# A change to a kernel

A Trainium2 kernel in raw Bass. Each change is traced through the code before it is run; then its result is given, and at the end why.

## The inputs

The reference program's inputs, by name, type and shape:

~~~text
L0_attn_x: float32 [4, 1024, 256]
L0_attn_w_qkv: float32 [6144, 256]
L0_attn_w_out: float32 [256, 2048]
L0_ffn_up_kernel: float32 [256, 1024]
L0_ffn_up_bias: float32 [1024]
L0_ffn_down_kernel: float32 [1024, 256]
L0_ffn_down_bias: float32 [256]
~~~

## The kernel

This version passes the check below. Parts that the changes do not touch are left out, as marked.

~~~python
import math
from contextlib import ExitStack
import numpy as np
import concourse.bass as bass
from concourse import mybir
F32 = mybir.dt.float32
F32R = mybir.dt.float32r
U32 = mybir.dt.uint32
ACT = mybir.ActivationFunctionType
ALU = mybir.AluOpType
AXX = mybir.AxisListType.X
BATCH, SEQ, DIM = 4, 1024, 256
HEADS, HEAD = 16, 128
FF = 1024
P = 128
TOK = BATCH * SEQ
TILES = TOK // P
BT = SEQ // P
# ... lines 19 to 21 left out
SCALE = 1.0 / math.sqrt(HEAD)
EPS = 1e-5
HALF = SEQ // 2
PAIRS = BATCH * HEADS // 2
PAIRS_PER_SEQ = HEADS // 2
CHUNK = 2 * P
QUARTERS = SEQ // CHUNK
SEQ_CHUNKS = HEADS * QUARTERS
PAIR_GROUPS = 12
QUAD = 32
QUADS = P // QUAD
CHUNK_MOVES = 2 * QUADS
WCOLS = 6 * HEAD
MX_COLS = 2 * DIM * FF // P
ROUNDS = PAIRS // 2
SEQ_ROUNDS = PAIRS_PER_SEQ // 2
# ... lines 38 to 44 stand in the diff
            return ctx.enter_context(nc.sbuf_tensor(name, shape, dt))
        def sem(name):
            return ctx.enter_context(nc.semaphore(name))
        def pb(name, shape):
            return ctx.enter_context(nc.psum_tensor(name, shape, F32))
        w_split = nc.dram_tensor("w_qkv_parts", [PAIRS_PER_SEQ, P, 2, CT, WCOLS], F32, kind="Internal").ap()
        wo_split = nc.dram_tensor("w_out_parts", [PAIRS_PER_SEQ, P, 2, 2, DIM], F32, kind="Internal").ap()
        ident = sb("ident", [P, P])
        cos = sb("cos", [P, SEQ])
        sin = sb("sin", [P, SEQ])
        seq_parts = sb("seq_parts", [P, BATCH, 2, CT, SEQ], F32R)
# ... lines 56 to 59 left out
        wo_raw = sb("wo_raw", [P, 2, DIM])
        wo_parts = sb("wo_parts", [P, 2, 2, DIM], F32R)
        wo_hi, wo_lo = wo_parts[:, :, 0], wo_parts[:, :, 1]
        qk_hi, qk_lo = seq_parts[:, 1], seq_parts[:, 2]
# ... lines 64 to 77 stand in the diff
        neg_max = sb("neg_max", [P, 16])
        row_sum = sb("row_sum", [P, 16])
        inv_sum = sb("inv_sum", [P, 16])
        ln_x = sb("ln_x", [P, LN_STEP, DIM])
        ln_xn = sb("ln_xn", [P, LN_STEP, DIM])
        ln_hi = sb("ln_hi", [P, CT, LN_STEP * P], F32R)
        ln_lo = sb("ln_lo", [P, CT, LN_STEP * P], F32R)
        ln_mean = sb("ln_mean", [P, BT])
# ... lines 86 to 89 left out
        ln_rstd = sb("ln_rstd", [P, BT])
# ... lines 91 to 107 left out
        slot_ps = pb("slot_ps", [P, 2, 512])
# ... lines 109 to 111 left out
        o_ps = pb("o_ps", [P, 512])
# ... lines 113 to 118 left out
        PARTS = {"qk0": slice(0, 256), "qk1": slice(256, 512), "v": slice(512, 768)}
# ... lines 120 to 132 left out
        rope_hi = sem("rope_hi")
        first_keys_pool = sem("first_keys_pool")
        first_qk_dve = sem("first_qk_dve")
        qk_ready = sem("qk_ready")
# ... lines 137 to 144 stand in the diff
        blocks_turned = sem("blocks_turned")
        keys_moved = [sem(f"keys_moved{n}") for n in range(4)]
        o_ready = sem("o_ready")
        o_hi_ready = sem("o_hi_ready")
        o_lo_ready = sem("o_lo_ready")
        inv_ready = sem("inv_ready")
        out_ready = sem("out_ready")
        y_added = sem("y_added")
        y_loaded = [sem(f"y_loaded{c}") for c in range(QUARTERS)]
# ... lines 154 to 159 stand in the diff
        ln_guess_ready = sem("ln_guess_ready")
        ln_xn_ready = sem("ln_xn_ready")
# ... lines 162 to 168 left out
        ln_link = sem("ln_link")
# ... lines 170 to 183 left out
        g_lo_ready = sem("g_lo_ready")
        down_ready = sem("down_ready")
# ... lines 186 to 207 stand in the diff
        def qk_number(part, n):
            return n + (4 if part == "qk1" else 0)
        def qk_slot(part, n):
            return (0 if part == "qk0" else 1), 1 - n // 2, n % 2
# ... lines 212 to 221 stand in the diff
            with eng.Fori(0, ROUNDS - 1) as i:
                for k in range(PEELED, PEELED + 16):
# ... lines 224 to 251 left out
        LN_COLS = slice(0, LN_STEP)
# ... lines 253 to 255 left out
        def _(sp):
# ... lines 257 to 280 left out
            def load_x(b):
                cols = bass.ds(b * SEQ, SEQ)
# ... lines 283 to 308 left out
            load_part(0, 0, "qk1", True)
# ... lines 310 to 313 left out
            for part in ("qk0", "v", "qk1"):
                store_part(0, part)
# ... lines 316 to 336 stand in the diff
                            load_y(b, n - 1)
                        if n < QUARTERS:
                            store_y(b - 1, n)
                    if k8 == 1:
                        if j == PAIRS_PER_SEQ - 1 and not last:
# ... lines 342 to 372 left out
                    if last_round and k == 10:
                        sp.dma_start(up_bias[:, :], d["up_bias"]).then_inc(bias_loaded, 16)
                        sp.dma_start(down_bias[:, :], d["down_bias"].to_broadcast([P, DIM])).then_inc(bias_loaded, 16)
# ... lines 376 to 383 left out
                                     d["mx"][:, MX_HALF:MX_COLS - MX_STEP]).then_inc(mx_w_loaded[1], 16)
                    if last_round and k == 15:
# ... lines 386 to 391 stand in the diff
            batch(BATCH - 1, False, True)
            def load_seq(b):
                for part in range(2):
                    sp.dma_start(seq_parts[:, b % 3, part].bitcast(F32),
                                 d["xnt"][part][:, :, b * SEQ:(b + 1) * SEQ]).then_inc(seq_loaded[b], 16)
# ... lines 397 to 417 left out
            for n in range(2):
# ... lines 419 to 444 stand in the diff
                m = qk_number(part, n)
                half = qk_slot(part, n)[2]
                cols = slice(half * HALF, (half + 1) * HALF)
                a, b = rope_a[:, m % 2, :], rope_b[:, m % 2, :]
                pool.wait_ge(rope_in, p * 8 + m + 1)
                nc.gpsimd.tensor_tensor(a, a, cos[:, cols], ALU.mult).then_inc(rope_mult, 1)
                nc.gpsimd.tensor_tensor(b, b, sin[:, cols], ALU.mult).then_inc(rope_mult, 1)
                pool.wait_ge(rope_mult, (p * 8 + m - FIRST_ROTATED) * 2 + 2)
                nc.gpsimd.tensor_tensor(a, a, b, ALU.add).then_inc(rope_sum, 1)
            def rotated_low(p, part, n):
                m = qk_number(part, n)
# ... lines 456 to 468 stand in the diff
                nc.gpsimd.tensor_tensor(w_lo[:, :, cols], w_raw[:, :, cols], w_hi[:, :, cols].bitcast(F32),
                                        ALU.subtract).then_inc(w_ready[part], 16)
            def wo_low(p, h):
                pool.wait_ge(wo_hi_ready[h], p + 1)
                nc.gpsimd.tensor_tensor(wo_lo[:, h, :], wo_raw[:, h, :], wo_hi[:, h, :].bitcast(F32),
                                        ALU.subtract).then_inc(wo_ready[h], 16)
# ... lines 475 to 483 left out
            w_low(0, "qk1")
            wo_low(0, 0)
            pool.wait_ge(const_loaded, 32)
            rotate(pool, nc.gpsimd, 0, "qk0", 1, "pool", 0).then_inc(first_keys_pool, 1)
            rotate(pool, nc.gpsimd, 0, "qk0", 3, "pool", 1).then_inc(qk_ready, 4)
            for n in range(2):
                rotate(pool, nc.gpsimd, 0, "qk1", n, "pool", n + 2).then_inc(qk_ready, 1)
            def step(i, k, first, last, splitting):
# ... lines 492 to 498 stand in the diff
                more_pairs = not (last and k >= 8)
                more = splitting and not (isinstance(p, int) and p + 1 >= PAIRS_PER_SEQ)
                if k8 == 0 and more:
                    w_low(p + 1, "qk0")
                if k8 == 2 and more:
                    w_low(p + 1, "v")
                if k8 == 3 and splitting:
                    wo_low(p, 1)
                if k8 == 4 and more:
                    w_low(p + 1, "qk1")
                if k8 == 6 and more:
# ... lines 510 to 544 stand in the diff
                for n in range(2):
                    pool.wait_ge(y_in_loaded[n], (b + 1) * 16)
                    for t in range(GT):
                        ins = nc.gpsimd.tensor_tensor(y_in[:, n, t], y_in[:, n, t], down_bias[:, :], ALU.add)
                    ins.then_inc(y_biased, 1)
        @block.scalar
        def _(act):
            def w_high(p, part, first=False):
                cols = PARTS[part]
# ... lines 554 to 564 left out
            def take_group(p, place, part, n, parity, bank, first=False):
                act.wait_ge(proj_ready, p * 12 + place + 1)
                if part == "v":
                    at = 2 * V_TILES[n]
                    rows = v_hi[:, parity, at:at + 2, :] if n in V_SPLIT else v_rows[:, parity, at - SPLIT:at - SPLIT + 2, :]
                    nc.scalar.activation(rows, bank.rearrange("p (a b) -> p a b", a=2), ACT.Copy).then_inc(v_ready, 1)
                    return
                m = qk_number(part, n)
                if first and m == 4:
                    act.wait_ge(first_qk_dve, 1)
                elif first and m == 5:
                    act.wait_ge(first_keys_pool, 1)
                elif not (first and m < 4):
                    act.wait_ge(qk_ready, p * 8 + m - 1)
                scale = SCALE if n // 2 == 1 else 1.0
                a, b = rope_slot(p, m)
                h = HEAD // 2
                nc.scalar.activation(a, bank, ACT.Copy, scale=scale)
                nc.scalar.activation(b[0:h], bank[h:P], ACT.Copy, scale=scale)
                nc.scalar.activation(b[h:P], bank[0:h], ACT.Copy, scale=scale).then_inc(rope_in, 1)
            def rotated_high(p, part, n):
# ... lines 586 to 593 stand in the diff
                act.wait_ge(max_ready, t + 1)
                col = k2 % 16
                nc.scalar.activation(probs[:, k2 % 4, :], s_ps[k2 % 2][:, :], ACT.Exp, bias=neg_max[:, col:col + 1],
                                     accum_out=row_sum[:, col:col + 1]).then_inc(probs_ready, 1)
            def probs_high(i, k):
                act.wait_ge(keys_moved[k % 4], chunk_moves(i, k))
                nc.scalar.activation(p_hi[:, k % 2], keys_first[:, k % 2, :, 0:SPLIT, :].bitcast(F32),
# ... lines 601 to 608 stand in the diff
                    if t >= LN_STEP:
# ... lines 610 to 615 stand in the diff
            w_high(0, "v", True)
            for n in range(4):
                act.wait_ge(first_turned, n + 1)
                c, cols = n % 2, slice((n // 2) * HALF, (n // 2 + 1) * HALF)
                nc.scalar.activation(x_hi[:, c, cols], s_ps[c][:, cols], ACT.Copy).then_inc(first_hi, 1)
            w_high(0, "qk1", True)
# ... lines 622 to 626 left out
            def step(i, k, first, last, splitting):
# ... lines 628 to 631 left out
                more_pairs = not (last and k >= 8)
                tail = last and k >= 16
# ... lines 634 to 639 left out
                if k % 8 == 4 and more:
                    w_high(p + 1, "qk1")
# ... lines 642 to 644 left out
                    high_out(c - 2, k % 2)
# ... lines 646 to 658 stand in the diff
                                         ACT.Copy).then_inc(ln_hi_ready, 1)
# ... lines 660 to 691 stand in the diff
                if not (first and f < 2):
                    act.wait_ge(g_lo_ready, g * FT + f - 1)
                nc.scalar.activation(g_full[:, f % 2, :], up_ps[f % 2], ACT.Gelu_apprx_tanh,
                                     bias=up_bias[:, f:f + 1]).then_inc(gelu_ready, 1)
            act.wait_ge(bias_loaded, 32)
            act.wait_ge(blocks_turned, TOK * HEADS // P)
# ... lines 698 to 703 left out
        def _(dve):
# ... lines 705 to 708 left out
            def turn(i, k, n, first):
                if n == 0 and not (first and k < 2):
                    dve.wait_ge(keys_moved[(k - 2) % 4], chunk_moves(i, k - 2))
# ... lines 712 to 721 stand in the diff
                nc.vector.reciprocal(inv_sum[:, at], row_sum[:, at]).then_inc(inv_ready, 1)
            def v_low(p, parity, n, bank):
                at = 2 * V_TILES[n]
# ... lines 725 to 734 stand in the diff
                dve.wait_ge(y_loaded[k % 4], (b + 1) * 16)
                for n in range(2):
                    col = (2 * k + n) % 16
                    rows = y[:, 2 * (k % 4) + n, :]
# ... lines 739 to 745 stand in the diff
                nc.vector.tensor_scalar(ln_mean[:, at], ln_mean[:, at], -1.0 / DIM, None, ALU.mult).then_inc(ln_mean_ready, 1)
            def variance(at, squares_before):
                dve.wait_ge(ln_sq_ready, squares_before + at.stop - at.start)
                nc.vector.tensor_scalar(ln_var[:, at], ln_sq[:, at], 1.0 / DIM, EPS, ALU.mult,
                                        ALU.add).then_inc(ln_var_ready, 1)
            def newton(n, at):
                dve.wait_ge(ln_guess_ready, n + 1)
                nc.vector.tensor_tensor(ln_step[:, at], ln_guess[:, at], ln_guess[:, at], ALU.mult).then_inc(ln_link, 1)
                dve.wait_ge(ln_link, n * LN_OWN + 1)
                nc.vector.tensor_tensor(ln_step[:, at], ln_step[:, at], ln_var[:, at], ALU.mult).then_inc(ln_link, 1)
# ... lines 756 to 759 left out
            def normalise(n, x, out, at):
                dve.wait_ge(ln_link, n * LN_OWN + 4)
                for t in range(at.start, at.stop):
                    last = nc.vector.tensor_scalar(out[:, t, :], x[:, t, :], ln_mean[:, t:t + 1], ln_rstd[:, t:t + 1],
                                                   ALU.add, ALU.mult)
                last.then_inc(ln_xn_ready, 1)
# ... lines 766 to 768 left out
            def quantise(i, part):
                def link(n, ins):
                    ins.then_inc(mx_link, 1)
                    dve.wait_ge(mx_link, i * MX_OWN + n)
                at_least = lambda mid: nc.vector.scalar_tensor_tensor(
                    mx_q[:, :], mx_abs[:, :], mid, mx_q[:, :], ALU.is_ge, ALU.add)
                if part == 0:
                    dve.wait_ge(mx_loaded, (i + 1) * 16)
                    link(1, nc.vector.tensor_scalar(mx_abs[:, :].bitcast(U32), mx_raw[:, :].bitcast(U32), 0x7FFFFFFF,
                                                    None, ALU.bitwise_and))
                    link(2, nc.vector.tensor_reduce(mx_amax[:, :], blocks(mx_abs), AXX, ALU.max))
                if part == 1:
# ... lines 781 to 806 stand in the diff
            xn_first = probs[:, 0:2, :].rearrange("p a (b c) -> p (a b) c", c=DIM)
            for h, at in enumerate(FIRST_HALVES):
                dve.wait_ge(y_loaded[2 * h], 16)
                dve.wait_ge(y_loaded[2 * h + 1], 16)
                mean(h, y, at)
            variance(FIRST_HALVES[0], 0)
            newton(0, FIRST_HALVES[0])
            variance(FIRST_HALVES[1], BT // 2)
# ... lines 815 to 817 left out
            for n in range(4):
                dve.wait_ge(first_hi, n + 1)
                c, cols = n % 2, slice((n // 2) * HALF, (n // 2 + 1) * HALF)
                nc.vector.tensor_tensor(x_lo[:, c, cols], s_ps[c][:, cols], x_hi[:, c, cols].bitcast(F32),
                                        ALU.subtract).then_inc(x_ready, 8)
            dve.wait_ge(const_loaded, 32)
            rotate(dve, nc.vector, 0, "qk0", 0, "dve", 0).then_inc(first_qk_dve, 1)
            rotate(dve, nc.vector, 0, "qk0", 2, "dve", 1).then_inc(first_qk_dve, 1)
            row_max(0, 0)
            row_max(1, 1)
# ... lines 828 to 844 stand in the diff
                if (k - 1, 1) == LN_SLOT:
                    dve.wait_ge(ln_hi_ready, i + 1)
                    nc.vector.tensor_tensor(ln_lo[:, :, :], slot_ps[:, 1].rearrange("p (a b) -> p a b", a=CT),
                                            ln_hi[:, :, :].bitcast(F32), ALU.subtract).then_inc(ln_lo_ready, 1)
                if not tail and not (last and k == 15):
                    row_max(t + 2, 2 * k + 2)
                if k == 2:
# ... lines 852 to 869 stand in the diff
                if not (first and f < 4):
# ... lines 871 to 873 left out
                nc.vector.tensor_tensor(g_lo[:, f % 4, :], g_full[:, f % 2, :], g_hi[:, f % 4, :].bitcast(F32),
                                        ALU.subtract).then_inc(g_lo_ready, 1)
# ... lines 876 to 899 left out
        def _(pe):
            def chain(out, terms, inc=None):
                for n, (w, m) in enumerate(terms):
                    ins = nc.tensor.matmul(out, w, m, start=(n == 0), stop=(n == len(terms) - 1))
                if inc is not None:
                    ins.then_inc(inc, 1)
            def project(part, n, bank):
# ... lines 907 to 919 left out
                cols, tok = slice(col, col + HEAD), slice(half * HALF, (half + 1) * HALF)
# ... lines 921 to 943 left out
            def scores(k2, p, tile_ready):
                head = (k2 // 8) % 2
# ... lines 946 to 949 left out
                for h in range(2):
                    keys = slice(h * HALF, (h + 1) * HALF)
                    k_hi, k_lo = qk_hi[:, head, 1, keys], qk_lo[:, head, 1, keys]
                    chain(s_ps[k2 % 2][:, keys], ((q_hi, k_hi), (q_hi, k_lo), (q_lo, k_hi)),
                          scores_ready if h == 1 else None)
            def values(i, k, first):
                c, p = i * 16 + k, i * 2 + k // 8
                pe.wait_ge(keys_moved[k % 4], chunk_moves(i, k))
# ... lines 958 to 976 stand in the diff
                last.then_inc(o_ready, 1)
            def output(c, k, p, first):
                head, slot = (k // 4) % 2, k % 2
                pe.wait_ge(o_lo_ready, c + 1)
                if not first:
                    pe.wait_ge(y_added, c)
                else:
                    pe.wait_ge(v_lo_ready, len(V_SPLIT))
                if k % 4 == 0:
                    pe.wait_ge(wo_ready[head], (p + 1) * 16)
# ... lines 987 to 993 left out
            def up(b, n, f):
# ... lines 995 to 1001 left out
                for m in range(2 * CT):
# ... lines 1003 to 1005 left out
                    ins = nc.tensor.matmul(up_ps[f % 2], up_w[:, block_at:block_at + P], seq_cols[:, at:at + HALF],
# ... lines 1007 to 1040 left out
            def step(i, k, first, last):
                c = i * 16 + k
                t = c * 2
                tail = last and k >= 16
# ... lines 1045 to 1050 left out
                def slot(n):
                    bank = slot_ps[:, n]
                    if (k, n) == LN_SLOT:
                        bank_free(i, k, n, first, last)
                        pe.wait_ge(ln_xn_ready, i + 3)
                        for m in range(CT * LN_STEP):
                            ins = nc.tensor.transpose(bank[:, m * P:(m + 1) * P],
# ... lines 1058 to 1060 left out
                    if (k, n) == MX_SLOT:
                        bank_free(i, k, n, first, last)
                        pe.wait_ge(mx_ready, i + 1)
                        for m in range(MX_STEP // P):
                            ins = nc.tensor.transpose(bank[:, m * P:(m + 1) * P], mx_q[:, m * P:(m + 1) * P], ident[:, :])
                        ins.then_inc(mx_turned_ready, 1)
                        return
                    g = group_at(k, n, last)
                    if not g:
                        return
# ... lines 1071 to 1077 stand in the diff
                        bank_free(i, k, n, first, last)
                    if num == 0:
                        pe.wait_ge(w_ready[part], (i * 2 + ahead + 1) * 16)
                    if place == 0 and ahead == 2:
                        pe.wait_ge(x_ready, ((i + 1) // 4 + 1) * 32)
                    project(part, num, bank)
                if tail:
# ... lines 1085 to 1134 left out
    cols = [w[0, :, 0], w[1, :, 0], w[0, :, 1], w[1, :, 1], w[2, :, 0], w[2, :, 1]]
# ... lines 1136 to 1149 left out
    ins = {n: nc.dram_tensor(f"in_{n}", a.shape, mybir.dt.from_np(a.dtype), kind="ExternalInput").ap() for n, a in arrays.items()}
# ... lines 1151 to 1154 left out
~~~

## The check

Each version is built for the chip and then run in the instruction-level simulator with its race detector on. The run must end, and the outputs must be finite and agree with the reference within bounds. A version can fail by a data race, a semaphore race, a deadlock, NaN or inf, wrong values, a read of memory that it has not written, or a refusal by the build. The simulator fills memory that was never written with NaN and refuses most reads of bytes that still belong to an earlier tile.

## Change 1, to the kernel above

~~~diff
--- before.py
+++ after.py
@@ -38,7 +38,7 @@
 MX_STEP = MX_COLS // ROUNDS
 LN_STEP = TILES // ROUNDS
 MX_HALF = MX_COLS // 2
-SPLIT = 2
+SPLIT = 4
 def layer(nc, d):
     with ExitStack() as ctx:
         def sb(name, shape, dt=F32):
@@ -64,14 +64,14 @@
         v_rows = sb("v_rows", [P, 2, BT - SPLIT, 2 * HEAD])
         v_hi = sb("v_hi", [P, 2, SPLIT, 2 * HEAD], F32R)
         p_hi = seq_parts[:, 3, 0].rearrange("p c s -> p (c s)")[:, 0:2 * SPLIT * CHUNK].rearrange(
-            "p (s a j q) -> p s a j q", s=2, a=QUADS, j=SPLIT)
+            "p (s a j q) -> p s a j q", s=2, a=2 * QUADS, j=SPLIT)
         v_lo = seq_parts[:, 3, 1].rearrange("p c s -> p (c s)")[:, 0:4 * SPLIT * HEAD].rearrange(
             "p (b j d) -> p b j d", b=2, j=SPLIT)
         rope_a = sb("rope_a", [P, 2, HALF])
         rope_b = sb("rope_b", [P, 2, HALF])
         probs = sb("probs", [P, 4, SEQ])
-        turned_blocks = sb("turned_blocks", [P, 2, QUADS, BT, 2, QUAD])
-        keys_first = sb("keys_first", [P, 2, QUADS, BT, 2 * QUAD], F32R)
+        turned_blocks = sb("turned_blocks", [P, 2, 2, QUADS, BT, QUAD])
+        keys_first = sb("keys_first", [P, 2, 2 * QUADS, BT, QUAD], F32R)
         o_hi = sb("o_hi", [P, 2, CHUNK], F32R)
         o_lo = sb("o_lo", [P, 2, CHUNK], F32R)
         y = sb("y", [P, BT, DIM])
@@ -137,8 +137,8 @@
         v_ready = sem("v_ready")
         v_lo_ready = sem("v_lo_ready")
         p_hi_ready = sem("p_hi_ready")
-        p_lo_pool = sem("p_lo_pool")
-        p_lo_dve = sem("p_lo_dve")
+        p_lo_front = sem("p_lo_front")
+        p_lo_back = sem("p_lo_back")
         scores_ready = sem("scores_ready")
         max_ready = sem("max_ready")
         probs_ready = sem("probs_ready")
@@ -154,6 +154,7 @@
         y_stored = sem("y_stored")
         ln_loaded = sem("ln_loaded")
         ln_sum_ready = sem("ln_sum_ready")
+        ln_centred = sem("ln_centred")
         ln_mean_ready = sem("ln_mean_ready")
         ln_sq_ready = sem("ln_sq_ready")
         ln_var_ready = sem("ln_var_ready")
@@ -186,22 +187,23 @@
         rows_ready = sem("rows_ready")
         out_stored = [sem(f"out_stored{n}") for n in range(2)]
         block = ctx.enter_context(nc.Block())
-        GROUPS = {(3, 0): (0, "qk0", 0), (3, 1): (1, "qk0", 1), (4, 0): (2, "qk0", 2), (4, 1): (3, "v", 0),
-                  (5, 0): (4, "qk0", 3), (6, 0): (5, "v", 1), (6, 1): (6, "v", 2), (7, 0): (7, "qk1", 0),
-                  (7, 1): (8, "qk1", 1), (0, 0): (9, "qk1", 2), (0, 1): (10, "v", 3), (1, 0): (11, "qk1", 3)}
+        GROUPS = {(2, 1): (0, "qk0", 0), (3, 1): (1, "qk0", 1), (4, 0): (2, "qk0", 2), (4, 1): (3, "v", 0),
+                  (5, 0): (4, "qk0", 3), (6, 0): (5, "v", 1), (6, 1): (6, "qk1", 0), (7, 0): (7, "v", 2),
+                  (7, 1): (8, "qk1", 1), (0, 0): (9, "qk1", 2), (0, 1): (10, "qk1", 3), (1, 0): (11, "v", 3)}
         FIRST_GROUPS = [(m, *g) for m, g in enumerate((("qk0", 0), ("qk0", 1), ("qk0", 2), ("qk0", 3), ("v", 0), ("v", 1),
                                                        ("v", 2), ("qk1", 0), ("qk1", 1)))]
         V_TILES = (1, 2, 0, 3)
         V_SPLIT = tuple(n for n in range(4) if V_TILES[n] < SPLIT // 2)
-        POOL_TILES, DVE_TILES = slice(0, 2), slice(2, SPLIT)
-        USED = {"qk0": 5, "v": 11, "qk1": 12}
+        FRONT, BACK = slice(0, 2), slice(2, SPLIT)
+        BACK_BY_DVE = (5, 6, 0, 1)
+        USED = {"qk0": 5, "v": 12, "qk1": 11}
         LN_SLOT, MX_SLOT = (5, 1), (13, 1)
-        MX_PARTS = {0: (0,), 5: (1,), 6: (2,), 7: (3,), 8: (4, 5), 9: (6,), 11: (7,)}
+        MX_PARTS = {0: (2,), 2: (3,), 3: (4,), 6: (5,), 7: (6, 7), 8: (8, 9), 10: (10,), 11: (11,), 12: (12,), 15: (0, 1)}
         def group_at(k, slot, last):
             g = GROUPS.get((k % 8, slot))
             if g is None:
                 return None
-            ahead = k // 8 + (1 if k % 8 >= 3 else 0)
+            ahead = k // 8 + (1 if k % 8 >= 2 else 0)
             if last and ahead > 1:
                 return None
             return (*g, ahead)
@@ -212,10 +214,6 @@
         PEELED = 4
         def chunk_moves(i, k):
             return (i * 4 + k // 4 + 1) * (CHUNK_MOVES * 16)
-        def as_queries(a):
-            return a.rearrange("p (t a q) -> p t a q", t=2, q=QUAD)
-        def as_quadrants(a):
-            return a.rearrange("p (a t q) -> p t a q", t=2, q=QUAD)
         def steps(eng, step):
             for k in range(PEELED):
                 step(0, k, True, False)
@@ -316,21 +314,20 @@
                 load_part(1, 1, part)
             store_wo(0, 0)
             load_wo(1, 1, 0)
-            def move_chunk(c, n, first):
-                slot = n % 2
-                sp.wait_ge(blocks_turned, c * 2 + 2)
-                if not (first and n < 2):
+            def move_tile(c, k, t):
+                slot = k % 2
+                sp.wait_ge(blocks_turned, c * 2 + t + 1)
+                if t == 0 and c >= 2:
                     sp.wait_ge(o_ready, c - 1)
                 for a in range(QUADS):
-                    for half in range(2):
-                        sp.dma_start(keys_first[half * (P // 2):(half + 1) * (P // 2), slot, a].rearrange("p j x -> p (j x)").bitcast(F32),
-                                     turned_blocks[a * QUAD:(a + 1) * QUAD, slot, 2 * half:2 * half + 2].rearrange(
-                                         "p b j t q -> p b (j t q)")).then_inc(keys_moved[n % 4], 16)
+                    sp.dma_start(keys_first[:, slot, t * QUADS + a].rearrange("p j q -> p (j q)").bitcast(F32),
+                                 turned_blocks[a * QUAD:(a + 1) * QUAD, slot, t].rearrange("p b j q -> p b (j q)")
+                                 ).then_inc(keys_moved[k % 4], 16)
             def batch(b, first, last):
                 for n in range(SEQ_CHUNKS):
                     p, j, k8 = b * PAIRS_PER_SEQ + n // 8, n // 8, n % 8
                     r, k = b * SEQ_ROUNDS + n // 16, n % 16
-                    move_chunk(b * SEQ_CHUNKS + n, n, first)
+                    move_tile(b * SEQ_CHUNKS + n, n, 1)
                     if not first:
                         if 1 <= n <= QUARTERS:
                             sp.wait_ge(y_stored, (b - 1) * (QUARTERS * 16) + 16 * n)
@@ -386,6 +383,9 @@
                         sp.wait_ge(mx_stored, ROUNDS * 16)
                         sp.dma_start(down_w[:, MX_HALF - MX_STEP:].bitcast(F32),
                                      d["mx"][:, MX_COLS - MX_STEP:]).then_inc(mx_w_loaded[1], 16)
+                    if not (last and n == SEQ_CHUNKS - 1):
+                        move_tile(b * SEQ_CHUNKS + n + 1, n + 1, 0)
+            move_tile(0, 0, 0)
             batch(0, True, False)
             for b in range(1, BATCH - 1):
                 batch(b, False, False)
@@ -419,26 +419,35 @@
                 sp.wait_ge(out_stored[n], 16 * (GROUPS_FF // 2))
         def rope_slot(p, m):
             if isinstance(p, int) and p == 0 and m in (2, 3):
-                first_rows = turned_blocks[:, 1].rearrange("p b j t q -> p (b j t q)")[:, (m - 2) * SEQ:(m - 1) * SEQ]
+                first_rows = turned_blocks[:, 1].rearrange("p t b j q -> p (t b j q)")[:, (m - 2) * SEQ:(m - 1) * SEQ]
                 return first_rows[:, 0:HALF], first_rows[:, HALF:SEQ]
             return rope_a[:, m % 2, :], rope_b[:, m % 2, :]
+        def by_remainder(a):
+            return a.rearrange("p (j k b) -> p j b k", k=QUAD, b=QUADS)
+        def as_remainders(a):
+            return a.rearrange("p (j b k) -> p j b k", k=QUAD, b=QUADS)
         def rotate(eng, engine, p, part, n, name, before):
             m = qk_number(part, n)
             head, kind, half = qk_slot(part, n)
             cols = slice(half * HALF, (half + 1) * HALF)
             a, b = rope_slot(p, m)
             hi, lo = qk_hi[:, head, kind, cols], qk_lo[:, head, kind, cols]
+            total, a_in, b_in = a, a, b
+            if kind == 1:
+                total, a_in, b_in = by_remainder(a), by_remainder(a), by_remainder(b)
+                hi, lo = as_remainders(hi), as_remainders(lo)
             own = rope_step[name]
             eng.wait_ge(rope_in, p * 8 + m + 1)
             engine.tensor_tensor(a, a, cos[:, cols], ALU.mult).then_inc(own, 1)
             engine.tensor_tensor(b, b, sin[:, cols], ALU.mult).then_inc(own, 1)
             eng.wait_ge(own, before * 4 + 2)
-            engine.tensor_tensor(hi, a, b, ALU.add).then_inc(own, 1)
+            engine.tensor_tensor(hi, a_in, b_in, ALU.add).then_inc(own, 1)
             eng.wait_ge(own, before * 4 + 3)
             engine.tensor_tensor(a, a, b, ALU.add).then_inc(own, 1)
             eng.wait_ge(own, before * 4 + 4)
-            return engine.tensor_tensor(lo, a, hi.bitcast(F32), ALU.subtract)
+            return engine.tensor_tensor(lo, total, hi.bitcast(F32), ALU.subtract)
         FIRST_ROTATED = 6
+        LN_OWN = 4
         @block.gpsimd
         def _(pool):
             def rotated_sum(p, part, n):
@@ -456,13 +465,20 @@
                 head, kind, half = qk_slot(part, n)
                 cols = slice(half * HALF, (half + 1) * HALF)
                 pool.wait_ge(rope_hi, p * 8 + m - FIRST_ROTATED + 1)
-                nc.gpsimd.tensor_tensor(qk_lo[:, head, kind, cols], rope_a[:, m % 2, :], qk_hi[:, head, kind, cols].bitcast(F32),
-                                        ALU.subtract).then_inc(qk_ready, 1)
-            def probs_low(c, slot):
+                total, hi, lo = rope_a[:, m % 2, :], qk_hi[:, head, kind, cols], qk_lo[:, head, kind, cols]
+                if kind == 1:
+                    total, hi, lo = by_remainder(total), as_remainders(hi), as_remainders(lo)
+                nc.gpsimd.tensor_tensor(lo, total, hi.bitcast(F32), ALU.subtract).then_inc(qk_ready, 1)
+            def probs_low(c, k):
+                slot = k % 2
                 pool.wait_ge(p_hi_ready, c + 1)
-                low = keys_first[:, slot, :, POOL_TILES, :]
-                nc.gpsimd.tensor_tensor(low, low.bitcast(F32), p_hi[:, slot, :, POOL_TILES, :].bitcast(F32),
-                                        ALU.subtract).then_inc(p_lo_pool, 1)
+                low = keys_first[:, slot, :, FRONT, :]
+                nc.gpsimd.tensor_tensor(low, low.bitcast(F32), p_hi[:, slot, :, FRONT, :].bitcast(F32),
+                                        ALU.subtract).then_inc(p_lo_front, 1)
+                if (k + 1) % 8 not in BACK_BY_DVE:
+                    low = keys_first[:, slot, :, BACK, :]
+                    nc.gpsimd.tensor_tensor(low, low.bitcast(F32), p_hi[:, slot, :, BACK, :].bitcast(F32),
+                                            ALU.subtract).then_inc(p_lo_back, 1)
             def w_low(p, part):
                 cols = PARTS[part]
                 pool.wait_ge(w_hi_ready[part], p + 1)
@@ -492,7 +508,7 @@
                 c = i * 16 + k
                 if k >= 16:
                     if k == 16:
-                        probs_low(c - 1, (k - 1) % 2)
+                        probs_low(c - 1, k - 1)
                     return
                 k8 = k % 8
                 p = i * 2 + k // 8
@@ -510,35 +526,48 @@
                     wo_low(p + 1, 0)
                 if k == 2:
                     guess(i + 2, LN_COLS)
+                if k8 == 0:
+                    if not first:
+                        rotated_low(p, "qk1", 0)
+                        probs_low(c - 1, k - 1)
+                        rotated_sum(p, "qk1", 1)
+                    rotated_sum(p, "qk1", 2)
                 if k8 == 1:
-                    rotated_sum(p, "qk1", 2)
                     if not first:
                         rotated_low(p, "qk1", 1)
-                if k8 == 5 and more_pairs:
-                    rotated_sum(p + 1, "qk0", 2)
-                    rotated_low(p + 1, "qk0", 1)
-                if not (first and k == 0):
-                    probs_low(c - 1, (k - 1) % 2)
-                if k8 == 0 and not first:
-                    rotated_low(p, "qk1", 0)
-                    rotated_sum(p, "qk1", 1)
-                if k8 == 1:
+                    probs_low(c - 1, k - 1)
                     rotated_low(p, "qk1", 2)
                     rotated_sum(p, "qk1", 3)
                 if k8 == 2:
                     rotated_low(p, "qk1", 3)
-                if k8 == 3 and more_pairs:
-                    rotated_sum(p + 1, "qk0", 0)
-                if k8 == 4 and more_pairs:
-                    rotated_low(p + 1, "qk0", 0)
-                    rotated_sum(p + 1, "qk0", 1)
-                if k8 == 5 and more_pairs:
-                    rotated_low(p + 1, "qk0", 2)
-                    rotated_sum(p + 1, "qk0", 3)
-                if k8 == 6 and more_pairs:
-                    rotated_low(p + 1, "qk0", 3)
-                if k8 == 7 and more_pairs:
-                    rotated_sum(p + 1, "qk1", 0)
+                    probs_low(c - 1, k - 1)
+                if k8 == 3:
+                    probs_low(c - 1, k - 1)
+                    if more_pairs:
+                        rotated_sum(p + 1, "qk0", 0)
+                if k8 == 4:
+                    if more_pairs:
+                        rotated_low(p + 1, "qk0", 0)
+                    probs_low(c - 1, k - 1)
+                    if more_pairs:
+                        rotated_sum(p + 1, "qk0", 1)
+                if k8 == 5:
+                    if more_pairs:
+                        rotated_low(p + 1, "qk0", 1)
+                    probs_low(c - 1, k - 1)
+                    if more_pairs:
+                        rotated_sum(p + 1, "qk0", 2)
+                if k8 == 6:
+                    if more_pairs:
+                        rotated_low(p + 1, "qk0", 2)
+                        rotated_sum(p + 1, "qk0", 3)
+                    probs_low(c - 1, k - 1)
+                    if more_pairs:
+                        rotated_low(p + 1, "qk0", 3)
+                if k8 == 7:
+                    probs_low(c - 1, k - 1)
+                    if more_pairs:
+                        rotated_sum(p + 1, "qk1", 0)
             steps_splitting(pool, step)
             pool.wait_ge(bias_loaded, 32)
             with pool.Fori(0, GROUPS_FF // 2) as b:
@@ -586,8 +615,10 @@
                 m = qk_number(part, n)
                 head, kind, half = qk_slot(part, n)
                 act.wait_ge(rope_sum, p * 8 + m - FIRST_ROTATED + 1)
-                nc.scalar.activation(qk_hi[:, head, kind, half * HALF:(half + 1) * HALF], rope_a[:, m % 2, :],
-                                     ACT.Copy).then_inc(rope_hi, 1)
+                total, hi = rope_a[:, m % 2, :], qk_hi[:, head, kind, half * HALF:(half + 1) * HALF]
+                if kind == 1:
+                    total, hi = by_remainder(total), as_remainders(hi)
+                nc.scalar.activation(hi, total, ACT.Copy).then_inc(rope_hi, 1)
             def exponentials(t, k2, first=False):
                 if not first:
                     act.wait_ge(blocks_turned, t - 3)
@@ -601,8 +632,7 @@
                                      ACT.Copy).then_inc(p_hi_ready, 1)
             def high_out(c, slot):
                 act.wait_ge(o_ready, c + 1)
-                nc.scalar.activation(as_queries(o_hi[:, slot, :]), as_quadrants(o_ps[:, 0:CHUNK]),
-                                     ACT.Copy).then_inc(o_hi_ready, 1)
+                nc.scalar.activation(o_hi[:, slot, :], o_ps[:, 0:CHUNK], ACT.Copy).then_inc(o_hi_ready, 1)
             def squares(n, x, at):
                 act.wait_ge(ln_mean_ready, n + 1)
                 for t in range(at.start, at.stop):
@@ -610,6 +640,21 @@
                         act.wait_ge(ln_sq_ready, t - LN_STEP + 1)
                     nc.scalar.activation(ln_xn[:, t % LN_STEP, :], x[:, t, :], ACT.Square, bias=ln_mean[:, t:t + 1],
                                          accum_out=ln_sq[:, t:t + 1]).then_inc(ln_sq_ready, 1)
+            def mean(n, loaded):
+                act.wait_ge(ln_loaded, loaded * 16)
+                for t in range(LN_STEP):
+                    ins = nc.scalar.activation(ln_xn[:, t, :], ln_x[:, t, :], ACT.Copy, scale=-1.0 / DIM,
+                                               accum_out=ln_mean[:, t:t + 1])
+                ins.then_inc(ln_mean_ready, 1)
+            def normalise(n):
+                act.wait_ge(ln_link, n * LN_OWN + 4)
+                act.wait_ge(ln_sq_ready, (n - 2) * LN_STEP + BT + LN_STEP)
+                for t in range(LN_STEP):
+                    nc.scalar.activation(ln_xn[:, t, :], ln_x[:, t, :], ACT.Identity, bias=ln_mean[:, t:t + 1]).then_inc(ln_centred, 1)
+                for t in range(LN_STEP):
+                    act.wait_ge(ln_centred, (n - 2) * LN_STEP + t + 1)
+                    ins = nc.scalar.activation(ln_xn[:, t, :], ln_xn[:, t, :], ACT.Identity, scale=ln_rstd[:, t:t + 1])
+                ins.then_inc(ln_xn_ready, 1)
             squares(0, y, FIRST_HALVES[0])
             squares(1, y, FIRST_HALVES[1])
             w_high(0, "qk0", True)
@@ -646,13 +691,11 @@
                 if k == 3 and not first:
                     act.wait_ge(ln_stored, i * 32)
                     act.wait_ge(mx_stored, i * 16)
+                def take(slot, g):
+                    take_group(i * 2 + g[3], *g[:3], g[3] % 2, slot_ps[:, slot])
                 g_before = None if tail or (first and k == 0) else group_at(k - 1, 1, last)
-                if g_before:
-                    take_group(i * 2 + g_before[3], *g_before[:3], g_before[3] % 2, slot_ps[:, 1])
-                if k % 8 == 5 and more_pairs:
-                    rotated_high(p + 1, "qk0", 1)
-                if k % 8 == 1 and not tail and not (first and k == 1):
-                    rotated_high(p, "qk1", 1)
+                if g_before and k % 8 != 1:
+                    take(1, g_before)
                 if (k - 1, 1) == LN_SLOT:
                     act.wait_ge(ln_turned, i + 1)
                     nc.scalar.activation(ln_hi[:, :, :], slot_ps[:, 1].rearrange("p (a b) -> p a b", a=CT),
@@ -660,32 +703,39 @@
                 if (k - 1, 1) == MX_SLOT:
                     act.wait_ge(mx_turned_ready, i + 1)
                     nc.scalar.activation(mx_turned[:, :], slot_ps[:, 1, 0:MX_STEP], ACT.Copy).then_inc(mx_copied, 1)
-                if tail and k == 16:
-                    probs_high(i, k - 1)
                 if not tail:
+                    if k == 1:
+                        mean(i + 2, i + 1)
                     if k == 2:
                         squares(i + 2, ln_x, LN_COLS)
-                    if k % 8 == 4 and more_pairs:
-                        rotated_high(p + 1, "qk0", 0)
+                    if k == 5:
+                        normalise(i + 2)
+                    if not (last and k == 15):
+                        exponentials(t + 2, 2 * k + 2, first and k == 0)
+                    if k % 8 == 1:
+                        rotated_high(p, "qk1", 2)
+                    if k % 8 == 2:
+                        rotated_high(p, "qk1", 3)
+                    g = group_at(k, 0, last)
+                    if g:
+                        take(0, g)
+                    if k % 8 == 1 and g_before:
+                        take(1, g_before)
                     if k % 8 == 6 and more_pairs:
                         rotated_high(p + 1, "qk0", 3)
-                    if k % 8 == 0 and not (first and k == 0):
-                        rotated_high(p, "qk1", 0)
-                    if k % 8 == 2:
-                        rotated_high(p, "qk1", 3)
-                    if not (first and k == 0):
-                        probs_high(i, k - 1)
                     if not (last and k == 15):
-                        exponentials(t + 2, 2 * k + 2, first and k == 0)
+                        exponentials(t + 3, 2 * k + 3, first and k == 0)
+                    if k % 8 == 3 and more_pairs:
+                        rotated_high(p + 1, "qk0", 0)
+                    if k % 8 == 4 and more_pairs:
+                        rotated_high(p + 1, "qk0", 1)
                     if k % 8 == 5 and more_pairs:
                         rotated_high(p + 1, "qk0", 2)
-                    if k % 8 == 1:
-                        rotated_high(p, "qk1", 2)
-                    g = group_at(k, 0, last)
-                    if g:
-                        take_group(i * 2 + g[3], *g[:3], g[3] % 2, slot_ps[:, 0])
-                    if not (last and k == 15):
-                        exponentials(t + 3, 2 * k + 3, first and k == 0)
+                    if k % 8 == 7 and more_pairs:
+                        rotated_high(p + 1, "qk1", 0)
+                    if k % 8 == 0 and not first:
+                        rotated_high(p, "qk1", 1)
+                    probs_high(i, k)
             steps_splitting(act, step)
             def gelu(g, f, first):
                 act.wait_ge(up_ready, g * FT + f + 1)
@@ -712,10 +762,9 @@
                 if n == 0 and first and k == 1:
                     dve.wait_ge(qk_ready, 4)
                 dve.wait_ge(probs_ready, (i * 16 + k) * 2 + n + 1)
-                for half in range(2):
-                    keys = probs[:, (2 * k + n) % 4, :].rearrange("p (j h q b) -> p h j b q", h=2, q=QUAD, b=2)[:, half]
-                    last = nc.vector.transpose(turned_blocks[:, k % 2, 2 * half:2 * half + 2, :, n, :].rearrange("p b j q -> p j b q"), keys)
-                last.then_inc(blocks_turned, 1)
+                nc.vector.transpose(turned_blocks[:, k % 2, n].rearrange("p b j q -> p j b q"),
+                                    probs[:, (2 * k + n) % 4, :].rearrange("p (j b q) -> p j b q", b=QUADS, q=QUAD)
+                                    ).then_inc(blocks_turned, 1)
             def invert(c, k2):
                 dve.wait_ge(probs_ready, c * 2 + 2)
                 at = slice(k2 % 16, k2 % 16 + 2)
@@ -725,10 +774,16 @@
                 dve.wait_ge(v_ready, p * 4 + n + 1)
                 nc.vector.tensor_tensor(v_lo[:, parity, at:at + 2, :], bank.rearrange("p (a b) -> p a b", a=2),
                                         v_hi[:, parity, at:at + 2, :].bitcast(F32), ALU.subtract).then_inc(v_lo_ready, 1)
+            def probs_low(c, k):
+                slot = k % 2
+                dve.wait_ge(p_hi_ready, c + 1)
+                low = keys_first[:, slot, :, BACK, :]
+                nc.vector.tensor_tensor(low, low.bitcast(F32), p_hi[:, slot, :, BACK, :].bitcast(F32),
+                                        ALU.subtract).then_inc(p_lo_back, 1)
             def low_out(c, slot):
                 dve.wait_ge(o_hi_ready, c + 1)
-                nc.vector.tensor_tensor(as_queries(o_lo[:, slot, :]), as_quadrants(o_ps[:, 0:CHUNK]),
-                                        as_queries(o_hi[:, slot, :].bitcast(F32)), ALU.subtract).then_inc(o_lo_ready, 1)
+                nc.vector.tensor_tensor(o_lo[:, slot, :], o_ps[:, 0:CHUNK], o_hi[:, slot, :].bitcast(F32),
+                                        ALU.subtract).then_inc(o_lo_ready, 1)
             def add_out(c, k, b):
                 dve.wait_ge(out_ready, c + 1)
                 dve.wait_ge(inv_ready, c + 1)
@@ -739,7 +794,6 @@
                     last = nc.vector.scalar_tensor_tensor(rows, w_ps[:, n * DIM:(n + 1) * DIM], inv_sum[:, col:col + 1],
                                                           rows, ALU.mult, ALU.add)
                 last.then_inc(y_added, 1)
-            LN_OWN = 4
             def mean(n, x, at):
                 nc.vector.tensor_reduce(ln_mean[:, at], x[:, at, :], AXX, ALU.add).then_inc(ln_sum_ready, 1)
                 dve.wait_ge(ln_sum_ready, n + 1)
@@ -781,26 +835,31 @@
                     link(3, nc.vector.tensor_scalar(mx_amax[:, :], mx_amax[:, :], 1e-30, None, ALU.max))
                     link(4, nc.vector.tensor_scalar(mx_amax[:, :].bitcast(U32), mx_amax[:, :].bitcast(U32), 0x7F800000,
                                                     None, ALU.bitwise_and))
+                if part == 2:
                     link(5, nc.vector.tensor_scalar(mx_half[:, :], mx_amax[:, :], 0.125, None, ALU.mult))
                     link(6, nc.vector.reciprocal(mx_inv[:, :], mx_amax[:, :]))
                     link(7, nc.vector.tensor_scalar(mx_inv[:, :], mx_inv[:, :], 4.0, None, ALU.mult))
-                if part == 2:
+                if part == 3:
                     link(8, nc.vector.tensor_tensor(blocks(mx_abs), blocks(mx_abs), wide(mx_inv), ALU.mult))
                     link(9, nc.vector.tensor_scalar(mx_q[:, :], mx_abs[:, :], 5.0, 2.0, ALU.is_ge, ALU.mult))
-                if part == 3:
+                if part == 4:
                     link(10, at_least(3.5))
+                if part == 5:
                     link(11, at_least(2.5))
-                if part == 4:
+                if part == 6:
                     link(12, nc.vector.tensor_scalar(mx_q[:, :], mx_q[:, :], 2.0, None, ALU.mult))
+                if part == 7:
                     link(13, at_least(1.75))
-                if part == 5:
+                if part == 8:
                     link(14, at_least(1.25))
+                if part == 9:
                     link(15, at_least(0.75))
-                if part == 6:
+                if part == 10:
                     nc.vector.tensor_scalar(mx_raw[:, :].bitcast(U32), mx_raw[:, :].bitcast(U32), 0x80000000, None,
                                             ALU.bitwise_and)
+                if part == 11:
                     link(16, at_least(0.25))
-                if part == 7:
+                if part == 12:
                     link(17, nc.vector.tensor_tensor(blocks(mx_q), blocks(mx_q), wide(mx_half), ALU.mult))
                     nc.vector.tensor_tensor(mx_q[:, :].bitcast(U32), mx_raw[:, :].bitcast(U32), mx_q[:, :].bitcast(U32),
                                             ALU.bitwise_or).then_inc(mx_ready, 1)
@@ -828,17 +887,16 @@
             for (place, part, n), bank in zip(FIRST_GROUPS, FIRST_BANKS):
                 if part == "v" and n in V_SPLIT:
                     v_low(0, 0, n, bank)
+            turn(0, 0, 0, True)
             def step(i, k, first, last):
                 c = i * 16 + k
                 t = c * 2
                 tail = last and k >= 16
                 has_out = not (first and k < 2)
                 if not tail:
-                    turn(i, k, 0, first)
+                    turn(i, k, 1, first)
                 if has_out:
                     low_out(c - 2, k % 2)
-                if not tail:
-                    turn(i, k, 1, first)
                 g = None if tail or (first and k == 0) else group_at(k - 1, 1, last)
                 if g and g[1] == "v" and g[2] in V_SPLIT:
                     v_low(i * 2 + g[3], g[3] % 2, g[2], slot_ps[:, 1])
@@ -852,18 +910,26 @@
                     variance(LN_COLS, i * LN_STEP + BT)
                 if not tail and not (last and k == 15):
                     row_max(t + 3, 2 * k + 3)
+                if k % 8 in BACK_BY_DVE and not (first and k == 0) and not (last and k == 17):
+                    probs_low(c - 1, k - 1)
+                g = None if tail else group_at(k, 0, last)
+                if g and g[1] == "v" and g[2] in V_SPLIT:
+                    v_low(i * 2 + g[3], g[3] % 2, g[2], slot_ps[:, 0])
                 if has_out:
                     invert(c - 2, 2 * k - 4)
                     add_out(c - 2, (k - 2) % 16, (i // 4) if k >= 2 else ((i - 1) // 4))
-                if k == 0:
-                    dve.wait_ge(ln_loaded, (i + 1) * 16)
-                    mean(i + 2, ln_x, LN_COLS)
-                if k == 3:
+                if not tail and not (last and k == 15):
+                    turn(i, k + 1, 0, first)
+                if k == 4:
                     newton(i + 2, LN_COLS)
-                if k == 4:
-                    normalise(i + 2, ln_x, ln_xn, LN_COLS)
+                if first and k == 0:
+                    quantise(i, 0)
+                    quantise(i, 1)
                 for part in MX_PARTS.get(k, ()):
-                    quantise(i, part)
+                    if k < 15:
+                        quantise(i, part)
+                    elif not last:
+                        quantise(i + 1, part)
             steps(dve, step)
             def split_gelu(g, f, first):
                 dve.wait_ge(gelu_ready, g * FT + f + 1)
@@ -958,19 +1024,26 @@
                 if not (first and k == 0):
                     pe.wait_ge(o_lo_ready, c)
                 if k % 8 == 0:
-                    pe.wait_ge(v_ready, p * 4 + 4)
+                    pe.wait_ge(v_ready, p * 4 + 3)
                     pe.wait_ge(v_lo_ready, (p + 1) * len(V_SPLIT))
                 parity, head, slot = (k // 8) % 2, (k // 4) % 2, k % 2
                 cols = slice(head * HEAD, (head + 1) * HEAD)
                 out = o_ps[:, 0:CHUNK]
-                for kt in range(SPLIT, BT):
+                def unsplit(kt, start):
                     nc.tensor.matmul(out, v_rows[:, parity, kt - SPLIT, cols], keys_first[:, slot, :, kt, :].bitcast(F32),
-                                     start=(kt == SPLIT), stop=False)
+                                     start=start, stop=False)
+                for kt in range(SPLIT, BT - 2):
+                    unsplit(kt, kt == SPLIT)
                 pe.wait_ge(p_hi_ready, c + 1)
                 for kt in range(SPLIT):
                     nc.tensor.matmul(out, v_hi[:, parity, kt, cols], p_hi[:, slot, :, kt, :], start=False, stop=False)
                     nc.tensor.matmul(out, v_lo[:, parity, kt, cols], p_hi[:, slot, :, kt, :], start=False, stop=False)
-                pe.wait_ge(p_lo_pool, c + 1)
+                if k % 8 == 0:
+                    pe.wait_ge(v_ready, p * 4 + 4)
+                for kt in range(BT - 2, BT):
+                    unsplit(kt, False)
+                pe.wait_ge(p_lo_front, c + 1)
+                pe.wait_ge(p_lo_back, c + 1)
                 for kt in range(SPLIT):
                     last = nc.tensor.matmul(out, v_hi[:, parity, kt, cols], keys_first[:, slot, :, kt, :],
                                             start=False, stop=(kt == SPLIT - 1))
@@ -1071,7 +1144,7 @@
                     place, part, num, ahead = g
                     if first and k == 0:
                         if n == 0:
-                            pe.wait_ge(v_ready, 1)
+                            pe.wait_ge(v_lo_ready, 1)
                         else:
                             pe.wait_ge(rope_in, 6)
                     else:
~~~

### Trace

1. Hunks in order.
 - SPLIT goes from 2 to 4, which resizes v_rows, v_hi, p_hi and v_lo.
 - turned_blocks and keys_first get new layouts with the same bytes.
 - p_lo_pool/p_lo_dve become p_lo_front/p_lo_back; ln_centred is added.
 - GROUPS, USED and MX_PARTS are rescheduled. as_queries and as_quadrants go.
 - SP: move_chunk becomes move_tile, four DMAs per tile.
 - rope: by_remainder/as_remainders permute key columns.
 - Pool: probs_low in two halves, step reordered.
 - Scalar: mean and normalise arrive, high_out is flat, step reordered.
 - Vector: one transpose per tile, probs_low for some chunks, turn(k+1, 0) moved to the end of the step, quantise in 13 parts.
 - PE: values splits its v_ready wait and waits on both p_lo semaphores; a first wait becomes `v_lo_ready, 1`.

2. Sizes. p_hi takes 2\*4\*256 = 2048 columns and its view is 2\*8\*4\*32 = 2048. seq_parts[:, 3, 0] holds CT\*SEQ = 2048, with CT = DIM/P = 2, so it fits exactly. v_lo takes 4\*4\*128 = 2048 and fits exactly. v_rows loses what v_hi gains. load_seq uses `b % 3`, so part 3 stays free.

3. Does the key permutation agree with V? The transpose puts key j\*128+b\*32+kk, query a\*32+q, at partition a\*32+kk, free (b, j, q). move_tile reads 32 partitions by b into 128 rows, so row r = kk\*4+b. That row must be token j\*128+kk\*4+b. by_remainder reads "(j k b)" and as_remainders writes "(j b k)", so column b\*32+k holds token k\*4+b. They agree. Queries (kind 0) are unpermuted, and quadrants t\*4+a give query order, so the flat high_out and low_out are right.

4. DMA counts. Two tiles of four DMAs give 8 = CHUNK_MOVES, so chunk_moves still means 128 per chunk. move_tile(c, k, 0) waits `o_ready, c - 1`, that is, chunk c-2 is finished, before it overwrites the slot. Tile 1 follows it on SP. turn(i, 16, 0) at k=15 waits keys_moved[14 % 4] with chunk_moves(i, 14), and writes slot 0 from probs[32 % 4 = 0]: consistent with the next round's k=0. turn(0, 1, 0) waits qk_ready 4, which frees Pool's first rope rows in turned_blocks[:, 1].

5. V groups. V_SPLIT is now n=0 and n=2 (tiles 1 and 0). Their groups are (4, 1) and (7, 0); v_low is called for slot 1 a step later and for slot 0 in its own step. values waits v_ready p\*4+3 before tiles 4 and 5 and p\*4+4 before tiles 6 and 7, which are V_TILES[3] = 3, group (1, 0). USED matches places 11 and 10. The bodies of bank_free and the PE step order are left out, so reuse of slot 0 after v_low cannot be closed on print.

6. LN moved to Scalar. mean writes ln_xn as scrap at k=1. The earlier transpose is closed by `act.wait_ge(ln_turned, i + 1)` in step 6. squares waits ln_mean_ready, normalise waits ln_link n\*4+4 and ln_sq_ready (n-2)\*2+10, which is 8 from the prologue plus 2 per round. The second pass over ln_xn waits ln_centred per tile. The counts hold.

7. quantise. Links 1 to 17 keep their order: parts 0 and 1 run at k=15 for i+1, then 2 to 12. The first round does 0 and 1 inside step 0, before part 2. mx_ready comes at k=12, before MX_SLOT (13, 1). The SP line that loads mx is left out, so whether it precedes DVE's wait at k=15 is not visible.

8. probs_low sharing. Pool does BACK when `(k + 1) % 8 not in BACK_BY_DVE`, so for k8 = 1, 2, 3, 6. DVE does it in step k+1 for k8 = 0, 4, 5, 7. Each chunk is done once: k=15 by DVE in step 16, and step 17 is excluded. Both engines increment p_lo_back, and PE waits `p_lo_back, c + 1`. Question: are the two engines' increments ordered at each change of owner?

9. Pool to DVE, chunk 3 to 4. DVE step 5 calls low_out(c-2 = 3) before probs_low(4). low_out waits o_hi_ready 4, which follows o_ready of chunk 3, which follows PE's wait for p_lo_back 4. That orders Pool's increment first. Chunk 6 to 7 is alike: DVE step 8 runs low_out(6) before probs_low(7).

10. DVE to Pool, chunk 0 to 1. Pool step 2 first runs rotated_low("qk1", 3), which waits rope_hi. Scalar gives that in step 2 after exponentials(t+2), which waits max_ready from DVE's row_max in step 2. DVE issues that after probs_low(0) of step 1, on a strict FIFO queue. This hand-over has an order.

11. DVE to Pool, chunk 5 to 6. DVE step 6 runs turn(6, 1), low_out(4), row_max(t+2), row_max(t+3), then probs_low(5), whose increment should bring p_lo_back to 6. Pool's BACK for chunk 6 is the first work of its step 7 and waits only `p_hi_ready, c + 1` = 7.

 - That value comes from probs_high(6) at the end of Scalar step 6. It needs keys_moved of chunk 6, so blocks_turned 14 from turn(6, 1), before probs_low(5) on DVE.
 - It also follows exponentials(t+3), which needs row_max(t+3), again before probs_low(5).
 - Scalar's high_out(c-2) concerns chunk 4, and Pool's rotated_low("qk0", 3) in step 6 waits rope_hi given after exponentials(t+2) of step 6.

 No printed wait puts DVE's increment for chunk 5 before Pool's for chunk 6.

12. Consequence. p_lo_back stands at 5. If DVE is slow, Pool's increment for chunk 6 raises it to 6, and PE's wait for chunk 5 passes while keys_first[slot 1, BACK] still holds the unsubtracted values. In the usual timing DVE comes first, since an Exp, a copy and Pool's FRONT subtraction stand between. But no printed wait orders the two increments, so either increment can meet the wait. Only a hidden PE order, with values(5) before the projection that Scalar takes in step 6, could close it.

13. The same slots otherwise: Pool writes slot 0 while DVE writes slot 1, so no bytes overlap there. ACT.Identity, Copy with accum_out, and fp32 tensor_tensor on Pool in SBUF are legal operands.

14. Weighing. Layout, sizes and LN counts close. The left-out lines (bank_free, mx load, PE order) leave some chance of a hang. The visible fault is the semaphore shared by Pool and DVE, unordered at chunk 5 to 6 of each pair. The forecast is a semaphore race on p_lo_back.

Verdict before the run: it fails with a semaphore race (chance of passing: 36 in 100).

### Result

The version failed with a semaphore race.

~~~text
SemaphoreRace: Pool (I-3788) increments semaphore 137:p_lo_back from 6 to 7 and is not ordered after PE (I-8784)'s wait for it >= 6, which can be met by DVE (I-7055) (incremented it to 6) and also by this update: on hardware the wait may pass after either.
~~~

## Trying a fix

Steps 11 and 12 found this: the update from 6 to 7 is Pool's BACK for chunk 6, the wait for >= 6 is PE's for chunk 5, and DVE's increment to 6 is chunk 5's. Each owner needs its own semaphore and count, which covers every hand-over.

~~~diff
--- before.py
+++ after.py
@@ -139,5 +139,6 @@
         p_hi_ready = sem("p_hi_ready")
         p_lo_front = sem("p_lo_front")
-        p_lo_back = sem("p_lo_back")
+        p_lo_back_pool = sem("p_lo_back_pool")
+        p_lo_back_dve = sem("p_lo_back_dve")
         scores_ready = sem("scores_ready")
         max_ready = sem("max_ready")
@@ -479,5 +480,5 @@
                     low = keys_first[:, slot, :, BACK, :]
                     nc.gpsimd.tensor_tensor(low, low.bitcast(F32), p_hi[:, slot, :, BACK, :].bitcast(F32),
-                                            ALU.subtract).then_inc(p_lo_back, 1)
+                                            ALU.subtract).then_inc(p_lo_back_pool, 1)
             def w_low(p, part):
                 cols = PARTS[part]
@@ -780,5 +781,5 @@
                 low = keys_first[:, slot, :, BACK, :]
                 nc.vector.tensor_tensor(low, low.bitcast(F32), p_hi[:, slot, :, BACK, :].bitcast(F32),
-                                        ALU.subtract).then_inc(p_lo_back, 1)
+                                        ALU.subtract).then_inc(p_lo_back_dve, 1)
             def low_out(c, slot):
                 dve.wait_ge(o_hi_ready, c + 1)
@@ -1044,5 +1045,9 @@
                     unsplit(kt, False)
                 pe.wait_ge(p_lo_front, c + 1)
-                pe.wait_ge(p_lo_back, c + 1)
+                by_dve = len([m for m in range(k % 8 + 1) if (m + 1) % 8 in BACK_BY_DVE])
+                if (k + 1) % 8 in BACK_BY_DVE:
+                    pe.wait_ge(p_lo_back_dve, p * len(BACK_BY_DVE) + by_dve)
+                else:
+                    pe.wait_ge(p_lo_back_pool, p * (8 - len(BACK_BY_DVE)) + k % 8 + 1 - by_dve)
                 for kt in range(SPLIT):
                     last = nc.tensor.matmul(out, v_hi[:, parity, kt, cols], keys_first[:, slot, :, kt, :],
~~~

Each semaphore now has one writer, whose later increments follow the counted ones on its own queue. Per pair, DVE counts 1 to 4 at chunks 0, 4, 5, 7 and Pool at chunks 1, 2, 3, 6; p adds four per pair. One more semaphore is used. The left-out bank_free, the mx load before DVE's wait at k=15 and the PE order were not reached for certain, so a hidden second fault remains the main risk. Chance of passing: 62 in 100.

The patched version passed the check.

The run confirms separate counts: it passes in the simulator; no chip was run. They are one cure, not the only one: ordering Pool's increment after DVE's or after PE's wait would also answer the message. The patch cures the fault and adds no order between DVE and Pool. For BACK, PE waits on the chunk's owner alone, and the change keeps its split of the work; the price is one semaphore. `bank_free`, the mx load and PE's order, which the forecast left open, held in this run, but no run tested them alone.

## Why change 1 failed

The deciding rule: a wait must not be met by either of two updates when the later one is ordered neither after the wait nor after the increments that the wait counted. Before the change `POOL_TILES` was `slice(0, 2)` and `DVE_TILES` was empty, so Pool alone did the subtraction and PE waited on `p_lo_pool`.

On a chip PE could read wrong values (not run); the Trainium skill's architecture page adds that engines synchronize only through semaphores.

The trace in hindsight. The forecast was right, and steps 11 and 12 decided it.

Step 11 has one slip: BACK for chunk 6 is "the first work of its step 7" on Pool. In `probs_low` the FRONT subtraction comes first, as step 12 then allows.

Step 10's order holds and is enough: it puts Pool's increment after the DVE increment that PE's wait counted.

The result settles step 12's doubt about a hidden PE order: none closes the pair. Steps 5 and 7 rested on left-out lines; the patched version keeps those parts and passes.

To carry over. When work counted on one semaphore is shared between two engines, check at each change of owner that the new owner's increment is ordered after the old owner's increment or after the consumer's wait for its value, or give each engine its own semaphore and count.
